# A change to a kernel

A Trainium2 kernel in Tile for eight cores. Each change is traced through the code before it is run; then its result is given, and at the end why.

## The inputs

From the reference program:

~~~python
kernel_name = 'mk_adj_ffn_d1_adj_r2_57984c'
~~~

The reference program's inputs, by name, type and shape, before any split over the cores:

~~~text
x: bfloat16 [4096, 128]
adj: bfloat16 [4096, 4096]
L0_gnn_kernel: bfloat16 [128, 128]
L0_gnn_bias: bfloat16 [128]
L0_gnn_beta: bfloat16 [4096]
L0_ffn_Wr: bfloat16 [128, 64]
L0_ffn_br: bfloat16 [64]
L0_ffn_W1: bfloat16 [64, 128, 256]
L0_ffn_b1: bfloat16 [64, 256]
L0_ffn_W2: bfloat16 [64, 256, 128]
L0_ffn_b2: bfloat16 [64, 128]
~~~

## The kernel

This version passes the check below.

~~~python
from concourse import mybir, bass
from concourse.libnrt import PhysicalAddress, get_dma_mask_from_physical, logical_to_physical_core_id
from concourse.masks import make_identity, make_upper_triangular
A = mybir.AluOpType
F = mybir.ActivationFunctionType
bf = mybir.dt.bfloat16
i32 = mybir.dt.int32
f32 = mybir.dt.float32
u32 = mybir.dt.uint32
C = 16
YW = 130
def input_shard_spec():
    rows = ("core_a", "core_b", "hbm")
    return {"x": (rows, None), "adj": (rows, None), "L0_gnn_beta": (rows,)}
def kernel(tc, ins, outs):
    nc = tc.nc
    out = outs[0]
    groups = [list(range(8))]
    with (
        tc.sbuf_pool(name="const", bufs=1) as cst,
        tc.sbuf_pool(name="work", bufs=1) as sb,
        tc.psum_pool(name="ps", bufs=1) as ps,
    ):
        gk = cst.tile([128, 128], bf, name="gk")
        x_lin = sb.tile([128, 4, 128], bf, name="x_lin")
        x_own = sb.tile([128, 4, 128], bf, name="x_own")
        adj = [sb.tile([128, 4096], bf, name=f"adj{t}") for t in range(2)]
        av = ins["adj"][0:256, :].rearrange("(p t) j -> p t j", t=2)
        def load_adj(q, t, h):
            q.dma_start(out=adj[t][:, h * 2048:(h + 1) * 2048], in_=av[:, t, h * 2048:(h + 1) * 2048])
        nc.scalar.dma_start(out=gk[:], in_=ins["L0_gnn_kernel"][:, :])
        nc.sync.dma_start(out=x_lin[:], in_=ins["x"].rearrange("(b p) f -> p b f", p=128))
        nc.scalar.preload_act_table_set("natural_log_exp_and_others")
        load_adj(nc.sync, 0, 0)
        nc.sync.dma_start(out=x_own[:].rearrange("p (h t) f -> p h t f", t=2), in_=ins["x"].rearrange("(h p t) f -> p h t f", h=2, t=2))
        beta_bf = cst.tile([128, 4], bf, name="beta_bf")
        nc.sync.dma_start(out=beta_bf[:].rearrange("p (h t) -> p h t", t=2), in_=ins["L0_gnn_beta"].rearrange("(h p t) -> p h t", h=2, t=2))
        wr_bf = cst.tile([128, 64], bf, name="wr_bf")
        nc.sync.dma_start(out=wr_bf[:], in_=ins["L0_ffn_Wr"][:, :])
        load_adj(nc.sync, 0, 1)
        nc.sync.dma_start(out=adj[1][:, 0:512], in_=av[:, 1, 0:512])
        gb = cst.tile([128, 128], bf, name="gb")
        def small_loads():
            nc.vector.memset(gb[0:1, 0:1], 0.0)
            nc.sync.dma_start(out=gb[:], in_=ins["L0_gnn_bias"][:].unsqueeze(0).to_broadcast([128, 128]))
            nc.sync.dma_start(out=br_bf[:], in_=ins["L0_ffn_br"][:].unsqueeze(0).to_broadcast([128, 64]))
            nc.sync.dma_start(out=b1r[:], in_=ins["L0_ffn_b1"][own8, :])
            nc.sync.dma_start(out=b2r[:], in_=ins["L0_ffn_b2"][own8, :])
        br_bf = cst.tile([128, 64], bf, name="br_bf")
        b1r = cst.tile([8, 256], bf, name="b1r")
        b2r = cst.tile([8, 128], bf, name="b2r")
        w1 = cst.tile([128, 8, 256], bf, name="w1")
        w2 = cst.tile([128, 8, 2, 128], bf, name="w2")
        sp_pid = nc.sync.partition_id()
        own8 = bass.ds(sp_pid * 8, 8)
        def load_w1():
            nc.sync.dma_start(out=w1[:], in_=ins["L0_ffn_W1"][own8, :, :].rearrange("e d h -> d e h"))
        def load_w2():
            nc.gpsimd.memset(w2[0:1, 0, 0, 0:1], 0.0)
            nc.sync.dma_start(out=w2[:], in_=ins["L0_ffn_W2"][own8, :, :].rearrange("e (p k) f -> p e k f", k=2))
        tailb = ps.tile([128, 4, 128], f32, name="tailb")
        turn = [0]
        own_tail = []
        def tail(w=128, b=0):
            if b == 2:
                if not own_tail:
                    own_tail.append(ps.tile([128, 4, 128], f32, name="pt", bufs=3))
                t = own_tail[0]
            else:
                t = tailb
            turn[0] += 1
            return t[:, turn[0] % 4, 0:w]
        def bank():
            return ps.tile([128, 512], f32, name="acc", bufs=2)
        warm = cst.tile([128, 128], bf, name="warm")
        idb = cst.tile([128, 128], bf, name="idb")
        eps = cst.tile([128, 1], f32, name="eps")
        cen = cst.tile([128, 128], bf, name="cen")
        idf = cst.tile([128, 128], f32, name="idf")
        tri = cst.tile([128, 128], bf, name="tri")
        iota_e = cst.tile([128, 64], f32, name="iota_e")
        iota_e1 = cst.tile([1, 64], f32, name="iota_e1")
        iota_c = cst.tile([128, 8, C, 8], bf, name="iota_c")
        ysend = sb.tile([128, 4, YW], bf, name="ysend")
        yself = sb.tile([128, 4, YW], bf, name="yself")
        def spin(n):
            idle = bank()
            for i in range(n):
                nc.tensor.matmul(idle[:, 0:128], lhsT=warm[:], rhs=warm[:], start=True, stop=True)
        def constants():
            nc.vector.memset(warm[:], 0.0)
            make_identity(nc, idb[:])
            nc.vector.memset(eps[:], 1e-5)
            nc.vector.memset(one[:], 1.0)
            nc.vector.memset(ysend[:, :, 128:YW], 1.0)
            for h in range(2):
                nc.gpsimd.memset(ev[h][:], 0.0)
            nc.vector.memset(yself[:, :, 128:YW], 1.0)
            spin(16)
            nc.vector.tensor_scalar(cen[:], idb[:], -1.0 / 128, None, op0=A.add)
        def more_constants():
            nc.gpsimd.tensor_copy(idf[:], idb[:])
            make_upper_triangular(nc, tri[:])
            nc.gpsimd.iota(iota_c[:], [[0, 8], [1, C], [0, 8]], base=1, channel_multiplier=0, allow_small_or_imprecise_dtypes=True)
            nc.gpsimd.iota(iota_e1[:], [[1, 64]], base=1, channel_multiplier=0, allow_small_or_imprecise_dtypes=True)
            nc.gpsimd.iota(iota_e[:], [[1, 64]], base=0, channel_multiplier=0, allow_small_or_imprecise_dtypes=True)
        def rstd_of(out_ap, var_ap):
            nc.scalar.activation(out_ap, var_ap, F.Ln, bias=eps[:, 0:1])
            nc.scalar.activation(out_ap, out_ap, F.Exp, scale=-0.5)
        yall = sb.tile([128, 8, 4 * YW], bf, name="yall")
        mk = lambda n: [sb.tile([128, 8, 2, C, 8], bf, name=f"{n}{h}") for h in range(2)]
        rx, sx, ry, sy = mk("rx"), mk("sx"), mk("ry"), mk("sy")
        ob = [sb.tile([128, 2, 128], bf, name=f"ob{h}") for h in range(2)]
        ev = [sb.tile([128, 8, 256], bf, name=f"ev{h}") for h in range(2)]
        flat = lambda t: t[:].rearrange("p r t c e -> p r (t c e)")
        xb = sb.tile([128, 4, 128], f32, name="xb")
        mv = sb.tile([128, 12, 2], f32, name="mv")
        rs = sb.tile([128, 12], f32, name="rs")
        kh = cst.tile([128, 128], bf, name="kh")
        kl = cst.tile([128, 128], bf, name="kl")
        wrc = cst.tile([128, 64], f32, name="wrc")
        xT = sb.tile([128, 512], bf, name="xT")
        def times_k(dst, cols, scale):
            pks = [ps.tile([128, 2, 128], f32, name="mm", bufs=2) for _ in range(2)]
            for b in range(4):
                pk = pks[b // 2][:, b % 2, :]
                nc.tensor.matmul(pk, lhsT=cols(b), rhs=kh[:], start=True, stop=False)
                nc.tensor.matmul(pk, lhsT=cols(b), rhs=kl[:], start=False, stop=True)
            for b in range(4):
                pk = pks[b // 2][:, b % 2, :]
                if b >= 2:
                    nc.scalar.activation(dst[:, b, 0:128], pk, F.Copy, scale=scale[:, b:b + 1])
                else:
                    nc.vector.tensor_scalar(dst[:, b, 0:128], pk, scale[:, b:b + 1], None, op0=A.mult)
        def four_stats(src, k):
            st = sb.tile([128, 4, 6], f32, name="st4", bufs=2)
            for b in range(4):
                nc.vector.bn_stats(st[:, b, :], src[:, b, :])
            for b in range(4):
                nc.vector.bn_aggr(mv[:, k + b, :], st[:, b, :])
        def own():
            pxT = ps.tile([128, 4, 128], bf, name="pt", bufs=3)
            pkc = tail()
            for b in range(4):
                nc.tensor.transpose(pxT[:, b, :], x_lin[:, b, :], idb[:])
            nc.tensor.matmul(pkc, lhsT=cen[:], rhs=gk[:], start=True, stop=True)
            nc.scalar.copy(xT[:], pxT[:].rearrange("p b q -> p (b q)"))
            st = sb.tile([128, 4, 6], f32, name="st4", bufs=2)
            for b in range(3):
                nc.vector.bn_stats(st[:, b, :], x_lin[:, b, :])
            nc.vector.tensor_copy(kh[:], pkc)
            nc.vector.bn_stats(st[:, 3, :], x_lin[:, 3, :])
            nc.vector.tensor_tensor(kl[:], pkc, kh[:], op=A.subtract)
            for b in range(4):
                nc.vector.bn_aggr(mv[:, b, :], st[:, b, :])
            rstd_of(rs[:, 0:4], mv[:, 0:4, 1])
            times_k(ysend, lambda b: xT[:, b * 128:(b + 1) * 128], rs[:, 0:4])
        def own_self():
            four_stats(x_own, 8)
            rstd_of(rs[:, 8:12], mv[:, 8:12, 1])
            times_k(yself, lambda b: xT[:].rearrange("f (h p t) -> f h t p", h=2, t=2)[:, b // 2, b % 2, :], rs[:, 8:12])
        beta = cst.tile([128, 4], f32, name="beta")
        br = cst.tile([128, 64], f32, name="br")
        dbeta = cst.tile([128, 4, 128], bf, name="dbeta")
        def own_rest():
            pw = tail(64)
            nc.tensor.matmul(pw, lhsT=cen[:], rhs=wr_bf[:], start=True, stop=True)
            nc.vector.tensor_copy(beta[:], beta_bf[:])
            for b in range(4):
                nc.vector.tensor_scalar(dbeta[:, b, :], idb[:], beta[:, b:b + 1], None, op0=A.mult)
            nc.vector.tensor_copy(wrc[:], pw)
            for b in range(4):
                nc.vector.tensor_tensor(xb[:, b, :], x_own[:, b, :], gb[:], op=A.add)
            nc.vector.tensor_copy(br[:], br_bf[:])
        aT = [sb.tile([128, 32, 128], bf, name=f"aT{t}") for t in range(2)]
        aT1 = sb.tile([128, 32, 256], bf, name="aTh")
        def T(b, g, dve):
            pt = ps.tile([128, 8, 128], bf, name="pt", bufs=3)
            for k in range(8):
                n = g * 8 + k
                nc.tensor.transpose(pt[:, k, :], adj[b][:, n * 128:(n + 1) * 128], idb[:])
            if dve:
                nc.vector.tensor_copy(aT[b][:, g * 8:(g + 1) * 8, :], pt[:])
            else:
                nc.scalar.copy(aT[b][:, g * 8:(g + 1) * 8, :], pt[:])
        def transposed_load(g):
            nc.sync.dma_start_transpose(aT1[:, g * 8:(g + 1) * 8, :], ins["adj"][256:512, g * 1024:(g + 1) * 1024])
        x1 = sb.tile([128, 4, 128], f32, name="x1")
        zb = sb.tile([128, 4, 128], bf, name="zb")
        sc = sb.tile([128, 4], f32, name="sc")
        S = [sb.tile([128, 8, C, 8], bf, name=f"S{b}") for b in range(4)]
        SG = [sb.tile([128, 8, C, 8], bf, name=f"SG{b}") for b in range(4)]
        m8 = sb.tile([128, 4, 8], f32, name="m8")
        lg = sb.tile([128, 4, 64], f32, name="lg")
        oh = sb.tile([128, 4, 2, 64], bf, name="oh")
        gt = sb.tile([128, 4, 64], bf, name="gt")
        gt2 = sb.tile([128, 4, 2, 64], bf, name="gt2")
        g = sb.tile([128, 3, 4], f32, name="g")
        gg = sb.tile([128, 4, 2], f32, name="gg")
        i8 = sb.tile([128, 4, 8], u32, name="i8")
        idx = sb.tile([128, 4, 2], f32, name="idx")
        one = cst.tile([128, 1], f32, name="one")
        sel = sb.tile([128, 4, 64], bf, name="sel")
        posm = sb.tile([128, 4, 64], bf, name="posm")
        accs = {}
        def Q(b, q):
            if q == 0:
                accs[b] = bank()
            pa = accs[b][:, 0:129]
            for n in range(q * 8, q * 8 + 8):
                r, c = divmod(n, 4)
                w = aT[b][:, n, :] if b < 2 else aT1[:, n, :].rearrange("p (q t) -> p t q", t=2)[:, b - 2, :]
                nc.tensor.matmul(pa, lhsT=w, rhs=yall[:, r, c * YW:c * YW + 129], start=(n == 0), stop=False)
            if q == 3:
                nc.tensor.matmul(pa, lhsT=dbeta[:, b, :], rhs=yself[:, b, 0:129], start=False, stop=True)
        def s0a(b):
            pa = accs.pop(b)
            nc.vector.reciprocal(sc[:, b:b + 1], pa[:, 128:129])
            nc.vector.scalar_tensor_tensor(x1[:, b, :], pa[:, 0:128], sc[:, b:b + 1], xb[:, b, :], op0=A.mult, op1=A.add)
        sts = {}
        def s0b(b):
            sts[b] = sb.tile([128, 6], f32, name="st", bufs=4)
            nc.vector.bn_stats(sts[b][:], x1[:, b, :])
        def s0c(b):
            nc.vector.bn_aggr(mv[:, 4 + b, :], sts.pop(b)[:])
        def s0(b):
            s0a(b), s0b(b), s0c(b)
        def over_slots(ap):
            return ap.rearrange("p (r e) -> p r e", r=8).unsqueeze(2).to_broadcast([128, 8, C, 8])
        pls = {}
        def s1a(b):
            pz = tail(128, b)
            nc.tensor.transpose(pz, x1[:, b, :], idf[:])
            pls[b] = sb.tile([128, 128], f32, name="xT1", bufs=2)
            nc.scalar.copy(pls[b][:], pz)
        def s1b(b):
            k = 4 + b
            rstd_of(rs[:, k:k + 1], mv[:, k, 1:2])
        def zs(b):
            k = 4 + b
            nc.gpsimd.tensor_scalar(zb[:, b, :], x1[:, b, :], mv[:, k, 0:1], rs[:, k:k + 1], op0=A.subtract, op1=A.mult)
        def s1(b):
            s1a(b), s1b(b), zs(b)
        def s2a(b):
            pl = tail(64, b)
            nc.tensor.matmul(pl, lhsT=pls.pop(b)[:], rhs=wrc[:], start=True, stop=True)
            pls[b] = pl
        def s2b(b):
            k = 4 + b
            nc.vector.scalar_tensor_tensor(lg[:, b, :], pls.pop(b), rs[:, k:k + 1], br[:], op0=A.mult, op1=A.add)
        def s2c(b):
            nc.vector.max(m8[:, b, :], lg[:, b, :])
        def s2d(b):
            nc.vector.tensor_scalar(sel[:, b, :], lg[:, b, :], m8[:, b, 1:2], None, op0=A.is_ge)
        def s2(b):
            s2a(b), s2b(b), s2c(b), s2d(b)
        def s3a(b):
            pr = tail(64, b)
            nc.tensor.matmul(pr, lhsT=tri[:], rhs=sel[:, b, :], start=True, stop=True)
            pls[b] = pr
        def s3b(b):
            nc.vector.tensor_tensor(posm[:, b, :], pls.pop(b), sel[:, b, :], op=A.mult)
        def s3c(b, rr=slice(0, 8)):
            nc.vector.tensor_tensor(S[b][:, rr], iota_c[:, rr], over_slots(posm[:, b, :])[:, rr], op=A.is_equal)
        def s3(b):
            s3a(b), s3b(b), s3c(b)
        def s4(b, on_dve=(False, False)):
            h, t = divmod(b, 2)
            for g in range(2):
                pd = bank() if b == 3 else ps.tile([128, 512], f32, name="mm", bufs=2)
                nc.tensor.matmul(pd[:], lhsT=zb[:, b, :],
                                 rhs=S[b][:, g * 4:(g + 1) * 4].rearrange("p r c e -> p (r c e)"), start=True, stop=True)
                d = sx[h][:, g * 4:(g + 1) * 4, t].rearrange("p r c e -> p r (c e)")
                if on_dve[g]:
                    nc.vector.tensor_copy(d, pd[:].rearrange("p (r f) -> p r f", r=4))
                else:
                    nc.scalar.copy(d, pd[:].rearrange("p (r f) -> p r f", r=4))
        G = [sb.tile([128, 8, 128], bf, name=f"G{b}") for b in range(4)]
        def pick(h):
            bs = slice(2 * h, 2 * h + 2)
            for b in (2 * h, 2 * h + 1):
                nc.vector.max_index(i8[:, b, :], m8[:, b, :], lg[:, b, :])
            nc.vector.tensor_copy(idx[:, bs], i8[:, bs, 0:2])
            nc.vector.tensor_tensor(
                oh[:, bs].rearrange("p t k e -> p (t k) e"),
                iota_e[:].unsqueeze(1).to_broadcast([128, 4, 64]),
                idx[:, bs].rearrange("p t k -> p (t k)").unsqueeze(2).to_broadcast([128, 4, 64]),
                op=A.is_equal,
            )
            nc.vector.tensor_tensor(g[:, 0, bs], m8[:, bs, 1], m8[:, bs, 0], op=A.subtract)
        def gates(h):
            bs = slice(2 * h, 2 * h + 2)
            nc.scalar.activation(g[:, 1, bs], g[:, 0, bs], F.Exp)
            nc.scalar.activation(g[:, 2, bs], g[:, 1, bs], F.Ln, bias=one[:, 0:1])
            nc.scalar.activation(gg[:, bs, 0], g[:, 2, bs], F.Exp, scale=-1.0)
            nc.gpsimd.tensor_tensor(gg[:, bs, 1], g[:, 1, bs], gg[:, bs, 0], op=A.mult)
            nc.gpsimd.tensor_tensor(
                gt2[:, bs].rearrange("p t k e -> p (t k) e"),
                oh[:, bs].rearrange("p t k e -> p (t k) e"),
                gg[:, bs].rearrange("p t k -> p (t k)").unsqueeze(2).to_broadcast([128, 4, 64]),
                op=A.mult,
            )
            nc.gpsimd.tensor_tensor(gt[:, bs], gt2[:, bs, 0, :], gt2[:, bs, 1, :], op=A.add)
        def gated(b, eng, rr=slice(0, 8)):
            eng.tensor_tensor(SG[b][:, rr], S[b][:, rr], over_slots(gt[:, b, :])[:, rr], op=A.mult)
        def prep_gate(b, eng):
            pg = ps.tile([128, 8, 128], bf, name="tailb") if b in (1, 3) else ps.tile([128, 8, 128], bf, name="pt", bufs=3)
            for r in range(8):
                nc.tensor.transpose(pg[:, r, :], SG[b][:, r].rearrange("p c e -> p (c e)"), idb[:])
            if eng is nc.scalar:
                eng.copy(G[b][:], pg[:])
            else:
                eng.tensor_copy(G[b][:], pg[:])
        bT = cst.tile([128, 3, 8], f32, name="bT")
        def biases():
            pb = ps.tile([128, 3, 8], bf, name="pt", bufs=3)
            for k in range(2):
                nc.tensor.transpose(pb[:, k, :], b1r[:].rearrange("e (h k) -> e k h", k=2)[:, k, :], idb[0:8, 0:8])
            nc.tensor.transpose(pb[:, 2, :], b2r[:], idb[0:8, 0:8])
            nc.vector.tensor_copy(bT[:], pb[:])
        hTs = {}
        def EA(h, e, act):
            mvg = rx[h][:, :, :, :, e].rearrange("p r t c -> p (r t c)")
            ph = ps.tile([128, 2, 256], f32, name="pt", bufs=3)
            hT = sb.tile([128, 2, 256], bf, name="hT", bufs=6)
            w1e = w1[:, e, :].rearrange("p (m k) -> p k m", k=2)
            for k in range(2):
                nc.tensor.matmul(ph[:, k, :], lhsT=w1e[:, k, :], rhs=mvg, start=True, stop=True)
            for k, act in enumerate(act if isinstance(act, tuple) else (act, act)):
                if act:
                    nc.scalar.activation(hT[:, k, :], ph[:, k, :], F.Relu, bias=bT[:, k, e:e + 1])
                else:
                    nc.vector.tensor_scalar(hT[:, k, :], ph[:, k, :], bT[:, k, e:e + 1], 0.0, op0=A.add, op1=A.max)
            hTs[h, e] = hT
        def EB(h, e, act):
            hT = hTs.pop((h, e))
            py = (bank() if e % 2 else ps.tile([128, 512], f32, name="mm", bufs=2))[:, 0:256]
            for k in range(2):
                nc.tensor.matmul(py, lhsT=w2[:, e, k, :], rhs=hT[:, k, :], start=(k == 0), stop=(k == 1))
            d = sy[h][:, :, :, :, e].rearrange("p r t c -> p (r t c)")
            if not act:
                nc.vector.tensor_scalar(d, py, bT[:, 2, e:e + 1], None, op0=A.add)
            else:
                nc.scalar.activation(d, py, F.Identity, bias=bT[:, 2, e:e + 1])
        ybs = {}
        def CT(b, split=True):
            h, t = divmod(b, 2)
            yb = sb.tile([128, 8, 128], bf, name="yb", bufs=2)
            parts = []
            for name, bufs, rr in (("pt", 3, range(0, 5)), ("mm", 2, range(5, 8))) if split else (("pt", 3, range(0, 8)),):
                py = ps.tile([128, len(rr), 128], bf, name=name, bufs=bufs)
                for j, r in enumerate(rr):
                    nc.tensor.transpose(py[:, j, :], ry[h][:, r, t].rearrange("p c e -> p (c e)"), idb[:])
                parts.append(py)
            ybs[b] = yb, parts
        def CE(b):
            yb, parts = ybs[b]
            if len(parts) == 1:
                nc.vector.tensor_copy(yb[:], parts[0][:])
            else:
                nc.vector.tensor_copy(yb[:, 0:5, :], parts[0][:])
                nc.scalar.copy(yb[:, 5:8, :], parts[1][:])
            ybs[b] = yb
        def CM(b):
            h, t = divmod(b, 2)
            po = bank()[:, 0:128]
            yb = ybs.pop(b)
            for i, r in enumerate(range(8)):
                nc.tensor.matmul(po, lhsT=G[b][:, r, :], rhs=yb[:, r, :], start=(i == 0), stop=(i == 7))
            nc.vector.tensor_tensor(ob[h][:, t, :], po, x1[:, b, :], op=A.add)
        cmax = sb.tile([1, 64], f32, name="cmax")
        ov = sb.tile([1, 64], f32, name="ov")
        past = sb.tile([128, 256], bf, name="past")
        excess = sb.tile([128, 1], f32, name="excess")
        flag = sb.tile([1, 1], i32, name="flag")
        cnt = sb.tile([1, 1], f32, name="cnt")
        nov = sb.tile([1, 1], i32, name="nov")
        def counts():
            pc = ps.tile([128, 512], f32, name="tailb")[0:1, 0:256]
            nc.tensor.matmul(pc, lhsT=tri[:, 127:128], rhs=sel[:].rearrange("p b e -> p (b e)"), start=True, stop=True)
            return pc
        def find_overflow():
            nc.gpsimd.tensor_scalar(past[:], posm[:].rearrange("p b e -> p (b e)"), -float(C), 0.0, op0=A.add, op1=A.max)
        def sum_overflow(last):
            pf = ps.tile([128, 512], f32, name="tailb")
            if last:
                nc.tensor.matmul(pf[0:1, 0:1], lhsT=excess[:], rhs=one[:], start=True, stop=True)
                nc.vector.tensor_scalar(flag[:], pf[0:1, 0:1], 1.0, None, op0=A.min)
            else:
                for k in range(2):
                    nc.tensor.matmul(pf[:, 0:1], lhsT=past[:, k * 128:(k + 1) * 128], rhs=tri[:, 127:128], start=(k == 0), stop=(k == 1))
                nc.vector.tensor_copy(excess[:], pf[:, 0:1])
        def overflow(some):
            with tc.If(some > 0):
                nc.vector.tensor_reduce(cmax[:], counts().rearrange("p (b e) -> p e b", b=4), axis=mybir.AxisListType.X, op=A.max)
                nc.vector.scalar_tensor_tensor(ov[:], cmax[:], C + 0.5, iota_e1[:], op0=A.is_gt, op1=A.mult)
                nc.vector.tensor_scalar(cmax[:], cmax[:], C + 0.5, None, op0=A.is_gt)
                nc.vector.tensor_reduce(cnt[:], cmax[:], axis=mybir.AxisListType.X, op=A.add)
                nc.vector.tensor_copy(nov[:], cnt[:])
                n = nc.values_load(nov[:], min_val=0, max_val=64)
                gov = sb.tile([128, 4, 64], f32, name="gov")
                zT = sb.tile([128, 512], bf, name="zT")
                pz = ps.tile([128, 4, 128], bf, name="pt", bufs=3)
                for b in range(4):
                    nc.tensor.transpose(pz[:, b, :], zb[:, b, :], idb[:])
                nc.vector.tensor_copy(zT[:], pz[:].rearrange("p b q -> p (b q)"))
                nc.vector.scalar_tensor_tensor(gov[:], posm[:], C + 0.5, gt[:], op0=A.is_gt, op1=A.mult)
                with tc.For_i(0, n, 1):
                    top = sb.tile([1, 8], f32, name="top")
                    topb = sb.tile([1, 1], bf, name="topb")
                    at = sb.tile([1, 1], i32, name="at")
                    nc.vector.max(top[:], ov[:])
                    nc.vector.tensor_copy(topb[:], top[:, 0:1])
                    nc.vector.tensor_scalar(at[:], top[:, 0:1], -1.0, None, op0=A.add)
                    nc.vector.scalar_tensor_tensor(ov[:], ov[:], top[:, 0:1], ov[:], op0=A.is_lt, op1=A.mult)
                    e = nc.values_load(at[:], engines=[mybir.EngineType.SP], min_val=0, max_val=63)
                    u1 = sb.tile([128, 256], bf, name="u1")
                    u2 = sb.tile([128, 2, 128], bf, name="u2")
                    c1b = sb.tile([128, 2], bf, name="c1b")
                    c1 = sb.tile([128, 2], f32, name="c1")
                    c2 = sb.tile([128, 128], bf, name="c2")
                    nc.sync.dma_start(out=u1[:], in_=ins["L0_ffn_W1"][bass.ds(e, 1), :, :].rearrange("o d h -> d (o h)"))
                    nc.sync.dma_start(out=u2[:], in_=ins["L0_ffn_W2"][bass.ds(e, 1), :, :].rearrange("o (p k) f -> p (o k) f", k=2))
                    nc.sync.dma_start(out=c1b[:], in_=ins["L0_ffn_b1"][bass.ds(e, 1), :].rearrange("o (p k) -> p (o k)", k=2))
                    nc.sync.dma_start(out=c2[:], in_=ins["L0_ffn_b2"][bass.ds(e, 1), :].to_broadcast([128, 128]))
                    pe = ps.tile([128, 512], f32, name="tailb")[:, 0:1]
                    col = sb.tile([128, 1], f32, name="col")
                    nc.tensor.matmul(pe, lhsT=tri[0:1, :], rhs=topb[:], start=True, stop=True)
                    nc.vector.tensor_scalar(col[:], pe, -1.0, None, op0=A.add)
                    one_e = sb.tile([128, 64], f32, name="one_e")
                    mine = sb.tile([128, 4, 64], f32, name="mine")
                    wt = sb.tile([128, 4], f32, name="wt")
                    nc.vector.tensor_scalar(one_e[:], iota_e[:], col[:, 0:1], None, op0=A.is_equal)
                    nc.vector.tensor_tensor(mine[:], gov[:], one_e[:].unsqueeze(1).to_broadcast([128, 4, 64]), op=A.mult)
                    nc.vector.tensor_reduce(wt[:], mine[:], axis=mybir.AxisListType.X, op=A.add)
                    nc.vector.tensor_copy(c1[:], c1b[:])
                    hO = sb.tile([128, 2, 512], bf, name="hO")
                    u1k = u1[:].rearrange("p (m k) -> p k m", k=2)
                    for k in range(2):
                        ph = bank()
                        nc.tensor.matmul(ph[:], lhsT=u1k[:, k, :], rhs=zT[:], start=True, stop=True)
                        nc.scalar.activation(hO[:, k, :], ph[:], F.Relu, bias=c1[:, k:k + 1])
                    py = ps.tile([128, 4, 128], f32, name="pt", bufs=3)
                    for b in range(4):
                        for k in range(2):
                            nc.tensor.matmul(py[:, b, :], lhsT=hO[:, k, b * 128:(b + 1) * 128], rhs=u2[:, k, :], start=(k == 0), stop=(k == 1))
                    yO = sb.tile([128, 4, 128], f32, name="yO")
                    nc.vector.tensor_tensor(yO[:], py[:], c2[:].unsqueeze(1).to_broadcast([128, 4, 128]), op=A.add)
                    for b in range(4):
                        nc.vector.scalar_tensor_tensor(x1[:, b, :], yO[:, b, :], wt[:, b:b + 1], x1[:, b, :], op0=A.mult, op1=A.add)
        E = mybir.EngineType
        D, ACT = False, True
        def gather(cc, dst, src, s):
            inc = cc.remote_dma_broadcast_einops(dst, src, remote_sem=cc.sems[s], repeat="R p f -> S p R f")
            cc.wait_inc(cc.sems[s], inc, acquire=[dst])
        def to_first(cc, dst, src, s):
            for arm in tc.SwitchCoreId([E.Pool], n=128):
                rank = arm.logical % 8
                chip = arm.logical - rank
                phys = [logical_to_physical_core_id(chip + r, arm.node_id_4) for r in range(8)]
                masks = [get_dma_mask_from_physical(p, phys[0]) for p in phys]
                pa = PhysicalAddress.from_phys(phys[0], node_id=arm.node_id_4)
                cc.remote_dma(dst[:, rank, :], src, remote_sem=cc.sems[s], pid=pa.pnc, routing_id=pa.rid, dma_engine_mask=masks[rank])
                if rank == 0:
                    cc.wait_inc(cc.sems[s], sum(m.bit_count() for m in masks), acquire=[dst])
        def a2a(cc, dst, src, s):
            inc = cc.remote_dma_broadcast_einops(flat(dst), flat(src), remote_sem=cc.sems[s], rearrange="R p S f -> S p R f")
            cc.wait_inc(cc.sems[s], inc, acquire=[flat(dst)])
        with tc.manual_schedule(engines={E.PE, E.DVE, E.Activation, E.Pool, E.SP}):
            with tc.collective(replica_groups=groups, shared_outs=[yall[:]], sems=1) as ca:
                constants()
                own()
                small_loads()
                gather(ca, yall[:], ysend[:].rearrange("p b f -> p (b f)"), 0)
            T(0, 0, True)
            own_self()
            T(0, 1, False)
            nc.scalar.dma_start(out=adj[1][:, 512:2048], in_=av[:, 1, 512:2048])
            T(0, 2, True), T(0, 3, False)
            more_constants()
            own_rest()
            nc.sync.dma_start_transpose(aT[1][:, 16:32, :], av[:, 1, 2048:4096])
            for g4 in range(4):
                transposed_load(g4)
            load_w1()
            spin(10)
            for q in range(4):
                Q(0, q)
            s0(0)
            T(1, 0, True)
            s1(0)
            T(1, 1, False)
            Q(1, 0)
            s2(0)
            Q(1, 1)
            s3(0)
            Q(1, 2), Q(1, 3)
            s0(1)
            Q(2, 0)
            s1(1)
            Q(3, 0)
            s2(1)
            s4(0, (False, False))
            s3(1)
            biases()
            Q(2, 1), Q(3, 1)
            pick(0)
            s4(1, (False, True))
            Q(2, 2)
            with tc.collective(
                replica_groups=groups,
                shared_outs=[flat(rx[0]), flat(rx[1]), flat(ry[0]), flat(ry[1]), ev[0][:], ev[1][:]],
                sems=6,
            ) as cc:
                a2a(cc, rx[0], sx[0], 0)
                load_w2()
                gates(0)
                lo, hi = slice(0, 4), slice(4, 8)
                Q(2, 3)
                s0(2)
                Q(3, 2), Q(3, 3)
                s1a(2), s1b(2)
                s0(3)
                gated(0, nc.gpsimd, lo)
                zs(2)
                s2a(2)
                s1a(3), s1b(3)
                zs(3)
                gated(0, nc.gpsimd, hi)
                s2b(2), s2c(2), s2d(2)
                EA(0, 0, ACT)
                s2a(3)
                s3a(2)
                s2b(3), s3b(2), s2c(3)
                s3c(2, lo)
                s2d(3)
                EA(0, 1, ACT)
                s3a(3)
                s3c(2, hi), s3b(3), s3c(3, lo), s3c(3, hi)
                s4(2, (False, False))
                s4(3, (False, True))
                a2a(cc, rx[1], sx[1], 1)
                gated(1, nc.gpsimd)
                for n in range(2, 14):
                    EA(n // 8, n % 8, n % 2 == 0)
                    if n == 3:
                        prep_gate(0, nc.vector)
                    if n > 2:
                        EB((n - 3) // 8, (n - 3) % 8, n not in (3, 9, 11, 13))
                    if n == 4:
                        pick(1)
                        find_overflow()
                    if n == 6:
                        prep_gate(1, nc.vector)
                    if n == 7:
                        gates(1)
                        gated(2, nc.gpsimd)
                    if n == 10:
                        a2a(cc, ry[0], sy[0], 2)
                        gated(3, nc.gpsimd)
                    if n in (8, 10):
                        sum_overflow(n == 10)
                    if n == 13:
                        some = nc.values_load(flag[:], min_val=0, max_val=1)
                EA(1, 6, ACT)
                EB(1, 3, ACT)
                EA(1, 7, (D, ACT))
                EB(1, 4, D)
                EB(1, 5, ACT)
                EB(1, 6, D)
                EB(1, 7, ACT)
                CT(0, False)
                a2a(cc, ry[1], sy[1], 3)
                overflow(some)
                CE(0)
                CT(1)
                CE(1)
                prep_gate(2, nc.scalar)
                CM(0)
                prep_gate(3, nc.vector)
                CM(1)
                ovw = out.rearrange("(r h p t) f -> h p r (t f)", r=8, h=2, t=2)
                to_first(cc, ev[0][:], ob[0][:].rearrange("p b f -> p (b f)"), 4)
                with tc.If(sp_pid == 0):
                    nc.sync.dma_start(out=ovw[0], in_=ev[0][:])
                CT(2), CE(2)
                CT(3), CE(3)
                CM(2), CM(3)
                to_first(cc, ev[1][:], ob[1][:].rearrange("p b f -> p (b f)"), 5)
                with tc.If(sp_pid == 0):
                    nc.sync.dma_start(out=ovw[1], in_=ev[1][:])
~~~

## The check

Each version is built for the chip and then run in the instruction-level simulator with its race detector on. The run must end, and the outputs must be finite and agree with the reference within bounds. A version can fail by a data race, a semaphore race, a deadlock, NaN or inf, wrong values, a read of memory that it has not written, or a refusal by the build. The simulator fills memory that was never written with NaN and refuses most reads of bytes that still belong to an earlier tile. Tile gives a tile its slot at its first write; tiles of one tag take their slots in the order in which the code first writes them, while other ready work may be reordered; a deadlock over slots is found when the kernel is built. The race detector takes semaphore waits and drains, with what follows from them, as order. Queue order serves between TensorE's matmuls and transposes, except in the row-tile case below; on another engine it does not order a compute instruction's write after an earlier compute instruction's read, whatever the distance. It also counts as data races, when nothing orders them, two engines on one PSUM bank and 32-partition quadrant, reads included; two matmuls from different row tiles of one tiling mode into one bank and quadrant; and two Pool instructions in which different Q7 cores both read or both write the same 16 partitions, the cores being counted from each operand's start partition. A wait on an engine's compute instruction covers its earlier compute instructions. Most reads of SBUF or PSUM bytes last written under another tensor's name are refused, padding included.

## Change 1, to the kernel above

~~~diff
--- before.py
+++ after.py
@@ -303,10 +303,13 @@
             nc.gpsimd.tensor_tensor(gt[:, bs], gt2[:, bs, 0, :], gt2[:, bs, 1, :], op=A.add)
         def gated(b, eng, rr=slice(0, 8)):
             eng.tensor_tensor(SG[b][:, rr], S[b][:, rr], over_slots(gt[:, b, :])[:, rr], op=A.mult)
-        def prep_gate(b, eng):
-            pg = ps.tile([128, 8, 128], bf, name="tailb") if b in (1, 3) else ps.tile([128, 8, 128], bf, name="pt", bufs=3)
+        def gate_turned(b):
+            pg = ps.tile([128, 8, 128], bf, name="tailb") if b in (1, 2) else ps.tile([128, 8, 128], bf, name="pt", bufs=3)
             for r in range(8):
                 nc.tensor.transpose(pg[:, r, :], SG[b][:, r].rearrange("p c e -> p (c e)"), idb[:])
+            return pg
+        def prep_gate(b, eng, pg=None):
+            pg = pg or gate_turned(b)
             if eng is nc.scalar:
                 eng.copy(G[b][:], pg[:])
             else:
@@ -326,7 +329,7 @@
             w1e = w1[:, e, :].rearrange("p (m k) -> p k m", k=2)
             for k in range(2):
                 nc.tensor.matmul(ph[:, k, :], lhsT=w1e[:, k, :], rhs=mvg, start=True, stop=True)
-            for k, act in enumerate(act if isinstance(act, tuple) else (act, act)):
+            for k in range(2):
                 if act:
                     nc.scalar.activation(hT[:, k, :], ph[:, k, :], F.Relu, bias=bT[:, k, e:e + 1])
                 else:
@@ -545,14 +548,14 @@
                     EA(n // 8, n % 8, n % 2 == 0)
                     if n == 3:
                         prep_gate(0, nc.vector)
-                    if n > 2:
+                    if 2 < n < 13:
                         EB((n - 3) // 8, (n - 3) % 8, n not in (3, 9, 11, 13))
-                    if n == 4:
+                    if n == 3:
                         pick(1)
                         find_overflow()
+                    if n == 5:
+                        prep_gate(1, nc.vector)
                     if n == 6:
-                        prep_gate(1, nc.vector)
-                    if n == 7:
                         gates(1)
                         gated(2, nc.gpsimd)
                     if n == 10:
@@ -563,21 +566,24 @@
                     if n == 13:
                         some = nc.values_load(flag[:], min_val=0, max_val=1)
                 EA(1, 6, ACT)
+                EB(1, 2, ACT)
+                EA(1, 7, D)
                 EB(1, 3, ACT)
-                EA(1, 7, (D, ACT))
                 EB(1, 4, D)
+                g2 = gate_turned(2)
                 EB(1, 5, ACT)
                 EB(1, 6, D)
                 EB(1, 7, ACT)
+                prep_gate(2, nc.scalar, g2)
                 CT(0, False)
                 a2a(cc, ry[1], sy[1], 3)
                 overflow(some)
                 CE(0)
                 CT(1)
                 CE(1)
-                prep_gate(2, nc.scalar)
+                g3 = gate_turned(3)
                 CM(0)
-                prep_gate(3, nc.vector)
+                prep_gate(3, nc.vector, g3)
                 CM(1)
                 ovw = out.rearrange("(r h p t) f -> h p r (t f)", r=8, h=2, t=2)
                 to_first(cc, ev[0][:], ob[0][:].rearrange("p b f -> p (b f)"), 4)
~~~

### Trace

1. The hunks in order.
 - `gate_turned` splits off `prep_gate`: the transposes go to a PSUM tile. Block 2 now takes tag `tailb` and block 3 takes `pt`; blocks 0 and 1 keep `pt` and `tailb`.
 - `EA` loses its tuple form of `act`.
 - In the loop, `EB` is skipped at n = 13. `pick(1)` and `find_overflow()` move from n = 4 to 3, `prep_gate(1)` from 6 to 5, and `gates(1)` with `gated(2)` from 7 to 6.
 - In the tail, `EB(1, 2, ACT)` is added and `EA(1, 7)` becomes all `D`. `g2` is turned after `EB(1, 4)` and copied by ScalarE before `CT(0)`. `g3` is turned before `CM(0)` and copied after it.

2. Space and tile shape. The tags hold `tailb` 1, `pt` 3, `acc` 2 and `mm` 2, which is 8 banks. A `[128, 8, 128]` bf16 tile is 8 × 128 × 2 = 2048 bytes, one bank. No tag gains a buffer, and SBUF gets no new tile.

3. Does any caller still pass a tuple? A tuple would be truthy and silently send both halves to ScalarE. The calls are `EA(0, 0, ACT)`, `EA(0, 1, ACT)`, the loop's `n % 2 == 0`, `EA(1, 6, ACT)` and `EA(1, 7, D)`. All are booleans. `D` is False, so both halves of (1, 7) run `op0=A.add, op1=A.max` on VectorE, with one PSUM input and a pointer scalar. That is the same relu as before.

4. Is every expert still done once?
 - The loop gives n = 3 → (0,0), n = 10 → (0,7), n = 11 → (1,0), n = 12 → (1,1). n = 13 gives none.
 - The tail gives (1,2), (1,3), (1,4), (1,5), (1,6), (1,7). All sixteen appear once, and `hTs.pop` finds its key each time.
 - `a2a(cc, ry[0], sy[0], 2)` at n = 10 follows EB(0,7), and `a2a(cc, ry[1], sy[1], 3)` follows EB(1,7). Both source buffers are complete in code order.

5. Can `hT`, with `bufs=6`, run out? At n = 12, after EB, tiles 10, 11 and 12 are live. n = 13 makes four. EA(1,6) makes five, EB(1,2) frees tile 10, and EA(1,7) makes five again. Six slots suffice even without the early free.

6. Accumulator slots in the tail.
 - `mm` is used by even e: (0,6), (1,0), (1,2), (1,4), (1,6). EB(1,2) takes the slot of (0,6), which was evacuated at n = 9 on VectorE, far earlier in every queue.
 - EB(1,4) takes that of (1,0), evacuated at n = 11 on VectorE. EB(1,6) waits for ScalarE's evacuation of (1,2), which is queued straight after EA(1,6)'s relus.
 - `acc` by odd e: (1,3) follows (0,7) and (1,1) in the same manner.
 - The relus on VectorE for (1,7) need only matmuls that TensorE issues after EB(1,2), whose operand is tile 10, already relued. No queue waits on something behind itself.

7. Moving `pick(1)` to n = 3: are its inputs written?
 - It reads `m8` and `lg` for blocks 2 and 3. Those come from `s2b`/`s2c` of 2 and 3, before the loop, on the same engine and tracked by tensor access. `iota_e` is from `more_constants`.
 - It writes `g[:, 0, 2:4]` and `oh[:, 2:4]`; `gates(0)` reads slices 0:2, which are disjoint.
 - `find_overflow` reads all of `posm`. Its last write is `s3b(3)`, before the loop, and the wait across engines is generated by Tile. `past` is first read at n = 8 by `sum_overflow(False)`, still later.

8. `gates(1)` at n = 6 reads `g[:, 0, 2:4]` from `pick(1)` at n = 3, and its Pool products feed `gated(2)`, which needs `S[2]` from `s3c(2, …)` before the loop. Pool instructions here cover partitions 0–127 with the same core split, so the stale-read hazard that the Trainium skill's GPSIMD Engine Reference gives between different cores does not arise: each core reads what it wrote. `one` is set in `constants`.

9. `prep_gate(1)` at n = 5 reads `SG[1]`, produced by `gated(1, nc.gpsimd)` before the loop. Its `tailb` slot belonged to the original `tailb` tile. The last use of that is `s3a(3)`'s `tail(64, 3)`, read by `s3b(3)` on VectorE before the loop. Does anything index the old tile afterwards? `tail` is called only in `own`, `own_rest`, `s1a`, `s2a` and `s3a`, so nothing does.

10. The `tailb` chain, one slot: gate 1 (n = 5, VectorE copy), `sum_overflow(False)` (n = 8), `sum_overflow(True)` (n = 10), g2, then `counts()` and `pe` inside `overflow`.
 - g2's transposes wait for `nc.vector.tensor_scalar(flag[:], pf[0:1, 0:1], …)`, queued at n = 10, long before.
 - g2 is released by `prep_gate(2, nc.scalar, g2)`, which stands before `overflow(some)`. So `counts()` inside the If finds the slot released. Had the copy stayed after the If, the slot would have been held; the moved line closes that.

11. Could the early g2 stall TensorE on Pool for ever? `SG[2]` is made at n = 6, ahead of Pool's `a2a` of `ry[0]` at n = 10, and it needs no received data. ScalarE's copy sits after EB(1,7)'s evacuation, and TensorE reaches EB(1,7) after g2 without needing that copy. No cycle.

12. g3 on `pt`. CT(0) holds a slot until CE(0). Inside the If, `pz` and `py` each take one. After it CT(1) takes one until CE(1), and g3 takes one, copied on VectorE after CM(0)'s add.
 - Between g3's write and its copy TensorE runs only CM(0), which needs `G[0]`, `yb` from CE(0) and an `acc` slot. CE(0) and CE(1) stand ahead of that copy. CT(2) is written after CM(1). At most two or three slots are live, so this closes.
 - `SG[3]` comes from `gated(3)` at n = 10, behind the issue of `a2a` of `ry[0]`. g3 follows CT(0), which needs that received data already, so no new cross-core dependence appears.

13. Bank conflicts: g2 and g3 sit alone in their banks, and two live tiles never share one. The Trainium skill's PSUM page says colliding engines on one bank and quadrant raise an error; ScalarE's read of g2 waits for all eight transposes of that tile, and the next `tailb` writer waits for the release.

14. Do the gates depend on the overflow pass? `overflow` changes `x1`, `ov`, `cmax` and its temporaries, and reads `gt`. It does not write `SG` or `S`, so G[2] made before it has the same value. `pg = pg or gate_turned(b)` depends on a tile being truthy; no printed line gives tiles a special truth value. For the calls without `pg`, `None` takes the new tile.

15. Weighing: no fault was met. The riskiest new access is g2's use of the single `tailb` slot ahead of the If, closed by `prep_gate(2, nc.scalar, g2)` before `overflow(some)`. The forecast is a pass, with a small remainder for the manual order and tile truthiness.

Verdict before the run: it passes the check (chance of passing: 90 in 100).

### Result

The version passed the check.

## Why change 1 passed

A near version deadlocked:

~~~text
concourse.bass_interp.DeadlockException: Deadlock detected!
Tile tailb_899 (needed by I-898, BassTileConditionalBlock from kernel.py::397) is waiting for a slot of tag 'tailb' (without tag= or offset=, a tile's tag is its name) of pool 'ps' (bufs=1); all of that tag's slots are held by tailb_865.
If the tiles on a line above must be live at the same time, raise bufs= for their tag or give some of them another tag.
Core 0, ins I-1000, InstTensorCopy from kernel.py::362 deadlocked waiting for instruction I-898, BassTileConditionalBlock from kernel.py::397 to start in instruction I-1000
[cut]
~~~

From that version to this one:

~~~diff
--- before.py
+++ after.py
@@ -575,9 +575,9 @@
                 EB(1, 6, D)
                 EB(1, 7, ACT)
+                prep_gate(2, nc.scalar, g2)
                 CT(0, False)
                 a2a(cc, ry[1], sy[1], 3)
                 overflow(some)
                 CE(0)
-                prep_gate(2, nc.scalar, g2)
                 CT(1)
                 CE(1)
~~~

The break was nearest at the single `tailb` slot. `gate_turned(2)` puts g2 in that tag, which has one buffer. `overflow(some)` asks for it again through `counts()` and, in its loop, through `pe`. `prep_gate(2, nc.scalar, g2)` stands before `overflow(some)`, so ScalarE's copy into `G[2]` can read g2 and release the slot before the conditional block starts.

In the near version that call stands after `CE(0)`, hence after the block. Its message says `tailb_899`, needed by I-898, the conditional block, waits while `tailb_865` holds the slot. By the code `tailb_865` is g2, the only `tailb` tile whose reader then stands behind the block, and `tailb_899` is a tile inside the block, by its place that of `counts()`. The copy that would release g2 is queued behind the block, and the block cannot start without the slot. I-1000, an `InstTensorCopy` waiting for I-898, is the VectorE copy of `CE(0)`: line 362, counted from the hunk headers, is the copy of an unsplit tile, and only `CT(0, False)` makes one.

The message supplies the slot rule. The order comes from the code, where `tc.manual_schedule` covers these engines. A cycle found while building gives no program, so nothing would reach a chip.

The trace in hindsight. The forecast was right. Step 10 decided it, and it also foretold the near version: "Had the copy stayed after the If, the slot would have been held". Step 11 added that g2 waits for nothing of the `ry` exchanges; its words "it needs no received data" are too wide, since `SG[2]` comes through `x1` from the gathered `yall`, which arrived long before.

Recounted: six `hT` slots against at most five live tiles, sixteen pairs of half and expert (eight experts, two halves) done once each, eight PSUM banks.

Step 14 left tile truthiness as a guess in `pg or gate_turned(b)`. The pass shows that the expression does no harm; by itself it does not show which operand was taken. The doubt of step 15 about the manual order is settled for the build and the simulator; the chip is not run.

To carry over. When a PSUM tile is written earlier and its copy is split off, list every later request for the same single-buffer tag, those inside an `If` included, and check that the releasing copy stands before them in the manual order.
